# A change to a kernel

A Trainium2 kernel in raw Bass. Each change is traced through the code before it is run; then its result is given, and at the end why.

## The inputs

From the reference program:

~~~python
kernel_name = 'mk_gps_d2_gnn_r16_a771d1'
~~~

The reference program's inputs, by name, type and shape:

~~~text
x: float32 [625, 1024]
src: int32 [20000]
dst: int32 [20000]
edge_type_8: int32 [20000]
L0_gnn_weight: float32 [8, 1024, 1024]
L0_gnn_root: float32 [1024, 1024]
L0_gnn_bias: float32 [1024]
L0_gnn_w_gate: float32 [2048, 1024]
L0_gnn_b_gate: float32 [1024]
L0_mix_Wq: float32 [1024, 1024]
L0_mix_bq: float32 [1024]
L0_mix_Wk: float32 [1024, 1024]
L0_mix_bk: float32 [1024]
L0_mix_Wv: float32 [1024, 1024]
L0_mix_bv: float32 [1024]
L0_mix_Wo: float32 [1024, 1024]
L0_mix_bo: float32 [1024]
L0_ffn_q_nw: float32 [255, 1024]
L0_ffn_q_nb: float32 [255]
L0_ffn_q_w1: float32 [256, 1024, 16]
L0_ffn_q_b1: float32 [256, 16]
L0_ffn_q_w2: float32 [256, 16, 1024]
L0_ffn_q_b2: float32 [256, 1024]
L0_ffn_k_nw: float32 [255, 1024]
L0_ffn_k_nb: float32 [255]
L0_ffn_k_w1: float32 [256, 1024, 16]
L0_ffn_k_b1: float32 [256, 16]
L0_ffn_k_w2: float32 [256, 16, 1024]
L0_ffn_k_b2: float32 [256, 1024]
L0_ffn_v_nw: float32 [255, 1024]
L0_ffn_v_nb: float32 [255]
L0_ffn_v_w1: float32 [256, 1024, 16]
L0_ffn_v_b1: float32 [256, 16]
L0_ffn_v_w2: float32 [256, 16, 1024]
L0_ffn_v_b2: float32 [256, 1024]
L0_ffn_f_nw: float32 [255, 1024]
L0_ffn_f_nb: float32 [255]
L0_ffn_f_w1: float32 [256, 1024, 16]
L0_ffn_f_b1: float32 [256, 16]
L0_ffn_f_w2: float32 [256, 16, 1024]
L0_ffn_f_b2: float32 [256, 1024]
L1_gnn_W: float32 [1024, 1024]
L1_gnn_b: float32 [1024]
L1_mix_Wq: float32 [1024, 1024]
L1_mix_bq: float32 [1024]
L1_mix_Wk: float32 [1024, 1024]
L1_mix_bk: float32 [1024]
L1_mix_Wv: float32 [1024, 1024]
L1_mix_bv: float32 [1024]
L1_mix_Wo: float32 [1024, 1024]
L1_mix_bo: float32 [1024]
L1_ffn_index_b: int32 [128]
L1_ffn_index_t: int32 [128]
L1_ffn_sw1: float32 [512, 1024]
L1_ffn_sb1: float32 [512]
L1_ffn_sw2: float32 [512, 1024]
L1_ffn_sb2: float32 [512]
L1_ffn_sw3: float32 [1024, 512]
L1_ffn_sb3: float32 [1024]
L1_ffn_s_ln_g: float32 [512]
L1_ffn_s_ln_b: float32 [512]
L1_ffn_sg_w: float32 [1, 1024]
L1_ffn_sg_b: float32 [1]
L1_ffn_eg_w: float32 [8, 1024]
L1_ffn_eg_b: float32 [8]
L1_ffn_exp_bias: float32 [8]
L1_ffn_ew1: float32 [8, 512, 1024]
L1_ffn_eb1: float32 [8, 512]
L1_ffn_ew2: float32 [8, 512, 1024]
L1_ffn_eb2: float32 [8, 512]
L1_ffn_ew3: float32 [8, 1024, 512]
L1_ffn_eb3: float32 [8, 1024]
L1_ffn_sel_ln_g: float32 [512]
L1_ffn_sel_ln_b: float32 [512]
~~~

## The kernel

This version passes the check below. Parts that the changes do not touch are left out, as marked.

~~~python
from contextlib import ExitStack
import concourse.bass as bass
from concourse import mybir
F32 = mybir.dt.float32
F32R = mybir.dt.float32r
F16 = mybir.dt.float16
I32 = mybir.dt.int32
U32 = mybir.dt.uint32
U16 = mybir.dt.uint16
ALU = mybir.AluOpType
ACT = mybir.ActivationFunctionType
AX = mybir.AxisListType
# ... lines 13 to 31 left out
    def at(self, *key):
        return (None, 0) if self.counting else self.value[key]
class Engine:
# ... lines 35 to 37 left out
    def wait_ge(self, *reached):
        for sem, value in reached:
            if value and self.passed.get(sem.name, 0) < value:
                self.e.wait_ge(sem, value)
                self.passed[sem.name] = value
# ... lines 43 to 59 left out
    def register(self, name):
        if name not in self.regs:
            self.regs[name] = self.e.alloc_register(f"{self.name}_{name}")
# ... lines 63 to 66 left out
def program(nc, ctx, A, out):
    points = Points()
    at = points.at
# ... lines 70 to 95 left out
    PS = ctx.enter_context(nc.psum_tensor("PS", [128, 4096], F32))
    def bank(i, n=1):
        return PS[:, i * 512:(i + n) * 512]
# ... lines 99 to 111 left out
    iota16 = const("iota16", [128, 640], F16)
    ones16 = const("ones16", [128, 128], F16)
# ... lines 114 to 184 left out
        first, ring = [r for r in RINGS if r[0] <= i][-1]
# ... lines 186 to 194 left out
        return HIGH[TURN[part] % NHIGH]
    def low_on_gpsimd(i):
        return i in (123, 124, 125)
    def load_parts(s, to, *free):
        while s.parts < to:
            i = s.parts
            p, src = PLACE_OF[i], PART[i]
            if TENANT[i] is not None:
                s.wait_ge(at("used", TENANT[i]))
            s.wait_ge(*free, s.before(RAWS[p]))
            s.e.dma_start(RAW[p][:, 0:src.shape[-1]], src).then_inc(*s.lands(RAWS[p], "raw", i))
            s.parts += 1
    def move_rows(x, out, in_, sem, *key):
        x.e.dma_start(out[0:112], in_[0:112]).then_inc(*x.step(sem, 16, []))
        x.e.dma_start(out[112:PT], in_[112:PT]).then_inc(*x.lands(sem, *key))
    def high_parts(a, to):
        while a.parts < to:
            i = a.parts
            a.parts += 1
            if i in TURN:
                w = PART[i].shape[-1]
                a.wait_ge(at("raw", i))
                if TURN[i] >= NHIGH:
                    a.wait_ge(at("used", SPLIT[TURN[i] - NHIGH]))
                a.e.activation(high_of(i)[:, 0:w], RAW[PLACE_OF[i]][:, 0:w], ACT.Copy).then_inc(*a.step(part_high, 1, [("high", i)]))
    def low_parts(v, to):
        while v.parts < to:
            i = v.parts
            v.parts += 1
            if i in TURN and low_on_gpsimd(i) == (v.name == "gpsimd"):
                w, p = PART[i].shape[-1], PLACE_OF[i]
                signal = gpsimd_out if v.name == "gpsimd" else part_low
                v.wait_ge(at("high", i))
                if v.name == "gpsimd":
                    v.wait_ge(v.last)
                v.e.tensor_tensor(LOW[p][:, 0:w], RAW[p][:, 0:w], high_of(i)[:, 0:w], ALU.subtract).then_inc(*v.step(signal, 1, [("low", i)]))
    def rows(p, dst, xh, xl, xs, part, kts, first, last):
        wh, wl = high_of(part), LOW[PLACE_OF[part]]
        p.wait_ge(at("high", part), at("low", part))
        for j, kt in enumerate(kts):
            c = slice(512 * j, 512 * j + 512)
            p.e.matmul(dst, xh[:, kt, xs], wh[:, c], start=first and j == 0, stop=False)
            p.e.matmul(dst, xh[:, kt, xs], wl[:, c], start=False, stop=False)
            ins = p.e.matmul(dst, xl[:, kt, xs], wh[:, c], start=False, stop=last and j == len(kts) - 1)
        return ins
    def rows_tile(p, t, parts, xh, xl, b, *key, first=True, last=True):
        for j, part in enumerate(parts):
            ins = rows(p, bank(b)[0:PT, :], xh, xl, cols(t), part, (2 * j, 2 * j + 1), first and j == 0, last and j == 3)
            keys = [("used", part)] if t == TT - 1 else []
            if j == 3:
                keys.append(key)
            if keys:
                ins.then_inc(*p.marks(*keys))
    def turn_tile(p, b, x, *key):
        ps = bank(b, 2).rearrange("p (k c) -> p k c", k=8)[:, :, 0:PT]
# ... lines 250 to 255 stand in the diff
    def low_tile(v, b, hi, lo, *key):
        ps = bank(b, 2).rearrange("p (k c) -> p k c", k=8)[:, :, 0:PT]
        v.e.tensor_tensor(lo, ps, hi, ALU.subtract).then_inc(*v.mark(*key))
    def rsqrt(v, x, r, w, h, *key):
        e = v.e
        e.tensor_scalar(w.bitcast(I32), x.bitcast(I32), 1, None, op0=ALU.arith_shift_right).then_inc(*v.mark())
        shifted = v.last
        e.tensor_scalar(h, x, -0.5, None, op0=ALU.mult).then_inc(*v.mark())
        v.wait_ge(shifted)
        e.tensor_scalar(r.bitcast(I32), w.bitcast(I32), -1.0, float(0x5F3759DF), op0=ALU.mult, op1=ALU.add).then_inc(*v.mark())
        for n in range(3):
            v.wait_ge(v.last)
            if x.shape[-1] == 1:
                e.scalar_tensor_tensor(w, r, r, h, op0=ALU.mult, op1=ALU.mult).then_inc(*v.mark())
            else:
                e.tensor_tensor(w, r, r, ALU.mult).then_inc(*v.mark())
                v.wait_ge(v.last)
                e.tensor_tensor(w, w, h, ALU.mult).then_inc(*v.mark())
            v.wait_ge(v.last)
            e.scalar_tensor_tensor(r, w, 1.5, r, op0=ALU.add, op1=ALU.mult).then_inc(*v.mark(*(key if n == 2 else ())))
    def moments(v, a, b, x, ready):
        summed = []
        for t in range(a, b):
            v.wait_ge(*ready(t))
            for h in range(2):
                v.e.bn_stats(lnst[:, t, h, :], x[:, t, 512 * h:512 * h + 512]).then_inc(*v.mark())
            summed.append(v.last)
        for t in range(a, b):
            v.wait_ge(summed[t - a])
            v.e.bn_aggr(lnmv[:, t, :], lnst[:, t, :, :].rearrange("p a b -> p (a b)")).then_inc(*v.mark())
    def deviations(v, a, b):
        v.wait_ge(v.last)
        v.e.tensor_scalar(lnt[:, 0, a:b], lnmv[:, a:b, 1], EPS, None, op0=ALU.add).then_inc(*v.mark())
        v.wait_ge(v.last)
        rsqrt(v, lnt[:, 0, a:b], rstd[:, a:b], lnt[:, 1, a:b], lnt[:, 5, a:b])
    def normalize(v, t, dst, x, scale, *key):
        v.e.tensor_scalar(dst, x, lnmv[:, t, 0:1], scale[:, t:t + 1], op0=ALU.subtract, op1=ALU.mult).then_inc(*v.mark(*key))
    XTH = place("xt_high", [128, 8, NP], F32R, R0)
    XTL = place("xt_low", [128, 8, NP], F32R, R0 + 20096)
    XN = place("x_rows", [PT, TT, D], F32, P1)
    EI0 = place("edges0", [128, 3, 128], I32, P1 + 59904)
    EI1 = place("edges1", [36, 3, 128], I32, P1 + 61440)
    NB, LOOK, LOOK0 = 40, 4, 24
    tidi = place("e_tidi", [128, 2], I32, P1 + 66432)
    bsti = place("e_bsti", [128, NB], I32, P1 + 66624)
    adj = scratch("adjacency", [PT, TT, 8, 640])
    cntd = scratch("counts", [8, 640])
    adjt = scratch("adjacency_sum", [640, N])
    rootd = scratch("x_root", [N, D])
    STG = [place(f"a_stage{i}", [PT + 1, TT, 8, 64], F32, P1 + 41280 + 10240 * i) for i in range(2)]
    TMP = [place(f"tmp{i}", [PT, 512], F32, P1 + 70688 + 2048 * i) for i in range(2)]
    OHS = place("one_src", [128, 9, 640], F16, SPARE)
    OHK = place("one_key", [128, 9, 128], F16, SPARE + 11520)
    E2 = place("e_cols", [128, 164, 2], F32, SPARE + 13824)
    EC = place("e_bucket", [128, 2, LOOK, 2], F32, SPARE + 15136)
# ... lines 311 to 366 left out
    def fill_half_tensor(p, n, half):
# ... lines 368 to 375 left out
        for j in (2 * half, 2 * half + 1):
            part = w[h][j]
            ins = rows(p, bank(b)[0:PT, :], XTH, XTL, cols(t), part, (2 * j, 2 * j + 1), j == 0, j == 3)
            keys = ([("used", part)] if t == TT - 1 else []) + ([("fill", n)] if j == 3 else [])
            if keys:
                ins.then_inc(*p.marks(*keys))
    def fill_out_vector(v, n):
        of, w, h, t = FILL[n]
        if of == "k":
            v.wait_ge(at("fill", n), at("bias k", h))
            v.e.tensor_tensor(KN[:, t, 512 * h:512 * h + 512], bank(4 + n % 2)[0:PT, :], BKV[h][:, :], ALU.add).then_inc(*v.mark("fill out", n))
        elif of == "v":
            v.wait_ge(at("fill", n), at("bias v", h))
            v.e.tensor_tensor(VN[:, t, 4 * h:4 * h + 4, 0:128], bank(4 + n % 2)[0:PT, :].rearrange("p (a c) -> p a c", a=4),
                              BKV[h][:, :].rearrange("p (a c) -> p a c", a=4), ALU.add).then_inc(*v.mark("fill out", n))
    def fill_out_scalar(a, n):
        of, w, h, t = FILL[n]
        i, sl = n % 2, slice(512 * h, 512 * h + 512)
        tmp = TMP[i][:, :]
        if of == "k":
            key_features_scalar(a, KN[:, t, sl], tmp, at("fill out", n), at("k", n - 2) if n > 1 else None, "k parts", n)
        elif of == "root":
            a.wait_ge(at("fill", n), at("k", 8 + i) if n < 22 else at("root stored", n - 2))
            a.e.activation(tmp, bank(4 + i)[0:PT, :], ACT.Copy).then_inc(*a.mark("fill out", n))
    def key_features_scalar(a, dst, tmp, ready, tmp_free, *key):
        a.wait_ge(ready)
        if tmp_free:
            a.wait_ge(tmp_free)
        a.e.activation(tmp, dst, ACT.Relu, scale=-1.0).then_inc(*a.mark())
        a.wait_ge(a.last)
        a.e.activation(tmp, tmp, ACT.Exp, scale=-1.0).then_inc(*a.mark())
        a.e.activation(dst, dst, ACT.Relu).then_inc(*a.mark(*key))
    def fill_out_gpsimd(g, n):
        of, w, h, t = FILL[n]
        dst = KN[:, t, 512 * h:512 * h + 512]
        if of == "k":
            g.wait_ge(g.last, at("k parts", n))
            g.e.tensor_tensor(dst, dst, TMP[n % 2][:, :], ALU.add).then_inc(*g.mark("k", n))
        if n == 9:
            g.wait_ge(at("k", 9))
            for i in range(2):
                bias_rows(g, BKV[i][:, :], A["L0_mix_bv"][512 * i:512 * i + 512], "bias v", i)
        if of == "root":
            sl, tmp = slice(512 * h, 512 * h + 512), TMP[n % 2][:, :]
            g.wait_ge(g.last, at("fill out", n), at("bias root", h))
            g.e.tensor_tensor(tmp, tmp, BKV[h][:, :], ALU.add).then_inc(*g.mark("root rows", n))
            g.wait_ge(g.last, g.before(rsem[n % 2]))
            g.e.dma_start(rootd[t * PT:(t + 1) * PT, sl], tmp).then_inc(*g.lands(rsem[n % 2], "root stored", n))
    TURN_BANK = (6, 0, 2, 6, 0)
    def load_bounds(x, g):
        x.wait_ge(at("bounds"))
        r = [x.register(f"bound{i}") for i in range(16)]
        x.e.load(r, bnd[0:1, 16 * g:16 * g + 16])
    def start_tensor(p):
        def turn(t):
            p.wait_ge(at("ident"), at("xn", t))
            if t > 2:
                p.wait_ge(at("xl", "x", t - 3))
            turn_tile(p, TURN_BANK[t], XN[:, t, :], "turned", "x", t)
# ... lines 435 to 440 stand in the diff
        for j, part in enumerate(Wk[0]):
            if j == 3:
                turn(2)
            for n in range(2):
                p.wait_ge(at("xl", "x", n))
                ins = rows(p, bank(4 + n)[0:PT, :], XTH, XTL, cols(n), part, (2 * j, 2 * j + 1), j == 0, j == 3)
                if j == 3:
                    ins.then_inc(*p.mark("fill", n))
        turn(3)
        fill(2)
        turn(4)
        fill(3)
        e = p.e
        for h, n in enumerate(NE):
            p.wait_ge(at("edge lo", h), at("xl", "x", 4))
            e.transpose(bank(0)[0:NB, h * 128:h * 128 + n], em[0:n, h, 0, :], ident[0:n, 0:n])
            p.wait_ge(at("edge hi", h))
            e.transpose(bank(1)[0:NB, h * 128:h * 128 + n], em[0:n, h, 1, :], ident[0:n, 0:n]).then_inc(*p.mark("edge bounds", h))
            e.transpose(bank(2)[:, h * 128:h * 128 + n], ESF[0:n, h, :], ident[0:n, 0:n])
            e.transpose(bank(3)[:, h * 128:h * 128 + n], EKF[0:n, h, :], ident[0:n, 0:n]).then_inc(*p.mark("edge cols", h))
        fill(4)
        p.wait_ge(at("bucket bounds"))
        e.transpose(bank(6)[0:1, 0:NB], lohi[:, 0:1], ident[0:NB, 0:NB])
        e.transpose(bank(6)[0:1, NB:2 * NB], lohi[:, 1:2], ident[0:NB, 0:NB]).then_inc(*p.mark("bounds turned"))
        fill(5)
    def look(e, ps, i, first, last):
        for m in range(TT):
            ins = e.matmul(ps[0:PT + 1, 128 * m:128 * m + 128], OHS[:, i, PT * m + 1:PT * m + PT + 2], OHK[:, i, :],
                           start=first and m in (0, 4), stop=last, skip_group_check=True)
        return ins
    def edges_tensor(p):
        e = p.e
        rounds = p.register("round")
        e.reg_mov(rounds, 0)
        for j in range(4):
            e.sem_inc(taken[j], 1)
        for b in range(NB):
            ps = bank(2 * (b % 2), 2)
            if b % 4 == 0:
                load_bounds(p, b // 4)
            p.wait_ge(at("ones beside"), at("zeros"), at("copied", b - 2) if b > 1 else at("edges") if b else at("bucket bounds"))
            some = LOOK if b else LOOK0
            for k in range(some):
                n = first_look(b) + k
                p.wait_ge(at("one hot", n))
                look(e, ps, n % 5, k == 0, k == some - 1).then_inc(*p.mark("looked", n))
                if b == 0 and k % 4 == 3:
                    fill_half_tensor(p, *halves(12 + k // 4))
            if not points.counting:
                r = [p.register(f"bound{i}") for i in range(16)]
                with e.If_ne(r[12 + b % 4], 0):
                    with e.Fori(0, r[12 + b % 4], 4):
                        e.reg_add(rounds, rounds, 1)
                        for j in range(4):
                            e.wait_ge(made[j], rounds)
                            look(e, ps, 5 + j, False, True).then_inc(taken[j], 1)
# ... lines 497 to 557 left out
    def start_vector(v):
# ... lines 559 to 562 left out
        e.tensor_copy(iota16[:, :], ii[:, :]).then_inc(*v.mark("iota16"))
        v.wait_ge(v.last)
        e.memset(VN[:, :, :, 128:130], 1.0).then_inc(*v.mark("ones v"))
# ... lines 566 to 645 left out
    def one_hot(e, i, b, src, key):
        e.tensor_scalar(OHS[:, i, 2:628], iota16[:, 0:626], src, None, op0=ALU.is_equal)
        return e.tensor_scalar(OHK[:, i, :], iota16[:, 0:128], 128.0 * b, key, op0=ALU.add, op1=ALU.is_equal)
# ... lines 649 to 696 left out
    def choose_vector(v):
# ... lines 698 to 700 left out
        e.tensor_scalar(rev8[:, :], iota16[:, 0:8], -1.0, 8.0, op0=ALU.mult, op1=ALU.add).then_inc(*v.mark("reversed"))
# ... lines 702 to 721 left out
    def start_gpsimd(g):
# ... lines 723 to 729 left out
        e.memset(ones16[:, :], 1.0).then_inc(*g.mark("ones"))
# ... lines 731 to 733 left out
        e.memset(OHS[:, :, 0:2], 1.0).then_inc(*g.mark("ones beside"))
# ... lines 735 to 798 left out
    def mixer_buffers(p, base, wq, wo, more):
# ... lines 800 to 803 left out
        m.tmp = [place(f"q_tmp{i}_{p}", [128, 2, NH], F32, base + 45056 + 2528 * i) for i in range(2)]
        m.BQ = const(f"bias_q_{p}", [128, 8], F32)
        m.AO = [place(f"ao{i}_{p}", [PT, D], F32, base + 45056 + 4096 * i) for i in range(2)]
        m.nrm = [const(f"norm{i}_{p}", [PT, 8], F32) for i in range(2)]
# ... lines 808 to 865 left out
    def mixer_scalar(a, m, before, out_rows, beside=lambda q: None):
# ... lines 867 to 937 left out
    def mix0_tensor(p):
        mixer_tensor(p, M0, [at("xl", "x", 4), at("pads")], [at("copied", 39)],
                     [at("k", 9), at("fill out", 19), at("ones v"), at("fill out", 28), at("fill out", 29)], lambda p, h, t: None)
# ... lines 941 to 1083 left out
    def turn_sum_vector(v, j):
# ... lines 1085 to 1088 left out
        v.e.scalar_tensor_tensor(TA[:, :, :], iota16[0:PT, 0:N].rearrange("p (m c) -> p m c", m=TT), tgt[:, j:j + 1], ps,
# ... lines 1090 to 1291 left out
    def leaf_numbers(v, S, n, lf, down):
        d = down[:, 0:n, :]
        v.wait_ge(v.last)
        v.e.scalar_tensor_tensor(d, iota16[0:PT, 0:128].unsqueeze(1).to_broadcast([PT, n, 128]), 2.0, S[:, :, 127:255], op0=ALU.mult, op1=ALU.add).then_inc(*v.mark())
# ... lines 1296 to 1315 left out
    def route_ranks_tensor(p, name, n, b, bank_ok):
        e, ps = p.e, bank(b)
        p.wait_ge(at("groups", name), at("triangle"), bank_ok)
        for t in range(TT):
            for u in range(t + 1):
                e.matmul(ps[0:PT, 8 * n * t:8 * n * t + 8 * n], (tri16 if u == t else ones16)[0:PT, 0:PT], G16[:, n * u:n * u + n, :].rearrange("p f g -> p (f g)"),
                         start=u == 0, stop=u == t)
        for t in range(TT):
            ins = e.matmul(ps[0:PT, 128:128 + 8 * n], ones16[0:PT, 0:PT], G16[:, n * t:n * t + n, :].rearrange("p f g -> p (f g)"), start=t == 0, stop=t == TT - 1)
        ins.then_inc(*p.mark("ranks", name))
    def route_slots_vector(v, name, n, b):
# ... lines 1327 to 1332 left out
        for i in range(n):
            for t in range(TT):
                e.tensor_scalar(SL16[i][:, t, :], iota16[0:PT, 0:128], rank[:, n * t + i:n * t + i + 1], None, op0=ALU.is_equal).then_inc(*v.mark())
# ... lines 1336 to 1343 left out
    def route_rows_vector(v, name, fs, b):
        v.wait_ge(at("tokens", name))
        for i, f in enumerate(fs):
# ... lines 1347 to 1351 left out
            v.e.tensor_tensor(OUTI[f][:, :], tmp, o[:, 0:8], ALU.add).then_inc(*v.mark("rows", f))
    def route_more_vector(v, name, fs, lf):
# ... lines 1354 to 1359 left out
        for i, f in enumerate(fs):
# ... lines 1361 to 1367 left out
            e.tensor_scalar(cnt[:, 32:36], iota16[0:1, 1:5], 128.0, cnt[:, 24 + i:25 + i], op0=ALU.mult, op1=ALU.is_lt).then_inc(*v.mark())
# ... lines 1369 to 1373 left out
    def nodes_tensor(p):
# ... lines 1375 to 1383 left out
        def first_rows():
            ps = bank(rows_bank(0), 2).rearrange("p (k c) -> p k c", k=8)
            p.wait_ge(at("rows in", 0), at("xl", "xn1", 4))
# ... lines 1387 to 1423 left out
    def nodes_vector(v):
# ... lines 1425 to 1477 left out
        e.tensor_scalar(thr[:, :], iota16[:, 0:9], 32.0, None, op0=ALU.mult).then_inc(*v.mark())
# ... lines 1479 to 1547 left out
        def __init__(self, first, end, table, gelu, picked=(), kept=None):
            self.first, self.end, self.table, self.gelu, self.picked, self.kept = first, end, table, gelu, picked, kept
    KQV, F = Run(0, 24, xn1d, False), Run(24, 32, None, True, picked=(24, 25), kept=31)
    def rows_of_group(n):
        return (XGH[n % 2], XGL[n % 2]) if n else XG_FIRST
    def rows_bank(n):
        return 6 if n in (0, 24) else 0
    def bias_load(x, layer, n, sems):
        f, g = GROUP[n]
        raw, i = (BR1, BR2)[layer], n // 2 % 2
        src = A[f"L0_ffn_{f}_bd"] if layer == 0 else A[f"L0_ffn_{f}_b2"]
        s = sems[layer][i]
        x.wait_ge(x.before(s))
        x.e.dma_start(raw[64 * i:64 * i + 64, :], src[32 * g:32 * g + 64, :]).then_inc(*x.lands(s, "bias in", layer, n))
    def bias_turn(n, layer):
        return 2 if (n, layer) == (0, 0) else 0
    def bias_slices(layer, n):
        i = n // 2 % 2
        raw, parts = ((BR1, B1), (BR2, B2))[layer]
        here, there = slice(64 * i, 64 * i + 64), slice(64 - 64 * i, 128 - 64 * i)
        return raw[here, :], parts[here, :], parts[there, :]
    def bias_high(a, run, layer, n):
        raw, high, low = bias_slices(layer, n)
        a.wait_ge(at("bias in", layer, n))
        if n > 0:
            a.wait_ge(at("leaf h", n - 1) if layer == 0 else at("leaf y", n - 1))
        a.e.activation(high, raw, ACT.Copy).then_inc(*a.mark("bias high", layer, n))
    def bias_low(v, run, layer, n):
        raw, high, low = bias_slices(layer, n)
        v.wait_ge(at("bias high", layer, n))
        v.e.tensor_tensor(low, raw, high, ALU.subtract).then_inc(*v.mark("bias low", layer, n))
    def gather(g, run, n):
        f, group = GROUP[n]
        i = n % 2
        g.wait_ge(at("rows", f), g.before(sx[i]))
        if n > 1:
            g.wait_ge(at("turned", "g", n - 2))
        g.e.indirect_dma_start(out=XR[i][:, :], **rows_of(run.table, OUTI[f][:, group:group + 1]), bounds_check=N - 1, oob_is_err=False).then_inc(*g.lands(sx[i], "rows in", n))
    def leaves_tensor(p, run, free, within, between):
        e = p.e
        def turn(n):
            ps = bank(0, 2).rearrange("p (k c) -> p k c", k=8)
            if n in run.picked:
                pick_rest_tensor(p, n)
            elif n != run.first:
                p.wait_ge(at("rows in", n), free["rows"])
                for k in range(8):
                    ins = e.transpose(ps[:, k, :], XR[n % 2][:, 128 * k:128 * k + 128], ident[:, :])
                ins.then_inc(*p.mark("turned", "g", n))
            free["rows"] = at("xl", "g", n)
            if n != run.first or n not in run.picked:
                turn_mask(n)
        def turn_mask(n):
            p.wait_ge(at("mask", n), free["hidden"])
            e.transpose(bank(4)[:, 0:128], LM[n % 2][:, :], ident[:, :]).then_inc(*p.mark("mask turned", n))
# ... lines 1603 to 1608 stand in the diff
            if n == run.first and n in run.picked:
                turn_mask(n)
            p.wait_ge(at("mask high", n), at("bias low", 0, n - n % 2))
            e.matmul(bank(7), LMT[n % 3][:, :], B1[:, :], start=False, stop=True).then_inc(*p.mark("leaf h", n))
            free["first"] = at("gelu", n) if run.gelu else at("hidden", n)
        def turn_h(n):
            ps = bank(4).rearrange("p (k c) -> p k c", k=4)
            p.wait_ge(at("hidden", n), free["hidden"])
            for k in range(4):
                ins = e.transpose(ps[:, k, :], HM[n % 2][:, 128 * k:128 * k + 128], ident[:, :])
            ins.then_inc(*p.mark("hidden turned", n))
            free["hidden"] = at("hidden low", n)
        def second(n):
            i = n % 2
            p.wait_ge(at("hidden low", n), *free["second"])
            for k, part in enumerate(Wf2[GROUP[n]]):
                if k == 3:
                    p.wait_ge(at("raw", part), at("hidden whole", n))
                    for h in range(2):
                        c = slice(512 * h, 512 * h + 512)
                        ins = e.matmul(bank(5 + h), HTW[i][:, :], RAW[PLACE_OF[part]][:, c], start=False, stop=False)
                    ins.then_inc(*p.mark("used", part))
                    continue
                p.wait_ge(at("high", part), at("low", part))
                wh, wl = high_of(part), LOW[PLACE_OF[part]]
                for h in range(2):
                    c = slice(512 * h, 512 * h + 512)
                    e.matmul(bank(5 + h), HTH[i][:, k, :], wh[:, c], start=k == 0, stop=False)
                    e.matmul(bank(5 + h), HTH[i][:, k, :], wl[:, c], start=False, stop=False)
                    ins = e.matmul(bank(5 + h), HTL[i][:, k, :], wh[:, c], start=False, stop=False)
                ins.then_inc(*p.mark("used", part))
            p.wait_ge(at("bias low", 1, n - n % 2))
            for h in range(2):
                c = slice(512 * h, 512 * h + 512)
                ins = e.matmul(bank(5 + h), LMT[n % 3][:, :], B2[:, c], start=False, stop=True)
            ins.then_inc(*p.mark("leaf y", n))
            free["second"] = [at("y out", n)]
        turn(run.first)
        for n in range(run.first, run.end + 1):
            if n < run.end:
                first(n)
            if n + 1 < run.end:
                turn(n + 1)
            within(p, n - run.first, free)
            if n > run.first:
                second(n - 1)
            if n < run.end:
                turn_h(n)
            between(p, n - run.first, free)
    def leaves_scalar(a, run, opening, within, between, collects=lambda a, u: None):
        e = a.e
        def turn(n):
            turn_rows(n)
            if n != run.first or n not in run.picked:
                turn_mask(n)
# ... lines 1664 to 1680 left out
        if run.first not in run.picked:
# ... lines 1682 to 1717 left out
    def leaf_mask(v, n):
        f, g = GROUP[n]
        some = iota16[:, 64 * (g // 2):64 * (g // 2) + 64].unsqueeze(1).to_broadcast([128, 2, 64])
# ... lines 1721 to 1762 left out
    def clear_rows(g, n):
# ... lines 1764 to 1768 left out
        g.e.indirect_dma_start(out=yb[f], out_offset=bass.IndirectOffsetOnAxis(ap=OUTI[f][:, group:group + 1], axis=0), in_=XR[i][:, :], in_offset=None,
                               bounds_check=N - 1, oob_is_err=False).then_inc(*g.lands(sx[i], "rows cleared"))
# ... lines 1771 to 1797 left out
    chain, fetched, begun = [{f: sem(f"more_{n}_{f}") for f in FF} for n in ("step", "rows", "begun")]
# ... lines 1799 to 1855 left out
    def round_vector(f):
        ps = bank(3)
        def group(r, g):
# ... lines 1859 to 1862 left out
            for t in range(TT):
                ins = e.tensor_scalar(RS[:, t, :], iota16[0:PT, 0:128], RC[:, t:t + 1], None, op0=ALU.is_equal)
# ... lines 1865 to 1870 left out
            e.tensor_scalar(RM[:, :], iota16[:, 0:32], RV[:, 1:2], None, op0=ALU.is_equal)
# ... lines 1872 to 1920 left out
        first = "kqvf".index(fs[0])
# ... lines 1922 to 1964 left out
    rank1 = gx[:, TT:2 * TT, :]
    F.table = yd
    KQV.split_end, F.split_end = 322, 392
    def rows_free():
        return [at("logits qv", 4), at("xl", "xn1", 4)] + [at("xn1 stored", t) for t in range(TT)]
    def logits_done():
        return [at("logits qv", 4), at("right qv", 4), at("xl", "xn1", 4)] + [at("xn1 stored", t) for t in range(TT)]
    def routed_kqv():
        return [at("routed", f) for f in "kqv"]
    def used_of(parts):
        return [at("used", i) for i in parts]
    def all_stored(f):
        first = "kqvf".index(f) * 8
        return [at("y stored", first + 6), at("y stored", first + 7)]
    THIRDS = [(t, ks) for t in range(TT - 1) for ks in (range(3), range(3, 6), range(6, 8))]
    COLLECTED = [("k", t) for t in range(TT)] + [("q", t) for t in range(TT)] + [("v", 0), ("v", 1)]
    def collect(a, f, t):
        n = COLLECTED.index((f, t))
        a.wait_ge(*all_stored(f), at("right qv", 4))
        if n > 1:
            a.wait_ge(at("xl", *COLLECTED[n - 2]))
        a.wait_ge(a.before(collect_sem[n % 2]))
        move_rows(a, QA[n % 2][:, :], yb[f][t * PT:(t + 1) * PT, :], collect_sem[n % 2], "collected", f, t)
    def collected(f, t):
        return QA[COLLECTED.index((f, t)) % 2]
    def q_bank(t):
        return 0 if t else 2
    def score_tensor(p, t, ks):
        p.wait_ge(at("xl", "q", t), at("k pad"), at("exp", t - 1) if t else at("rows", "v"))
        for k in ks:
            for n, (x, w) in enumerate(((QTH, KTH), (QTH, KTL), (QTL, KTH))):
                for h in range(2):
                    ins = p.e.matmul(bank(2 + h)[0:PT, 0:NH], x[:, k, 0:PT], w[:, k, NH * h:NH * h + NH], start=k == 0 and n == 0, stop=k == 7 and n == 2)
        if ks[-1] == 7:
            ins.then_inc(*p.mark("score", t))
    def turn_collected(p, f, t, free):
        p.wait_ge(at("collected", f, t), free["rows"])
        turn_tile(p, 0, collected(f, t), "turned", f, t)
        free["rows"] = at("xl", f, t)
    def score_part_tensor(p, n, free):
        if 0 <= n < len(THIRDS):
            t, ks = THIRDS[n]
            score_tensor(p, t, ks)
            if ks[-1] == 7:
                turn_collected(p, "q", t + 1, free)
    def kqv_tensor(p):
        free = {"rows": at("right qv", 4), "hidden": at("rows", "k"), "first": at("xl", "xn1", 4), "second": [at("xl", "xn1", 3), at("xl", "xn1", 4)]}
        def within(p, u, free):
            if u == 18:
                p.wait_ge(at("collected", "q", 0), at("rows", "v"))
                turn_tile(p, q_bank(0), collected("q", 0), "turned", "q", 0)
            score_part_tensor(p, 2 * u - 37, free)
        def between(p, u, free):
            if u == 2:
                route_ranks_tensor(p, "qv", 2, 2, at("right k", 4))
# ... lines 2020 to 2025 stand in the diff
            score_part_tensor(p, 2 * u - 36, free)
        leaves_tensor(p, KQV, free, within, between)
    def turn_weights_tensor(p, t):
        b = 4 if t else 0
        ps = bank(b, 2)[0:PT, :].rearrange("p (k c) -> p k c", c=128)[:, 0:TT, 0:PT]
        p.wait_ge(at("exp", t))
        p.wait_ge(*[at("el", t - 1)] if t > 1 else [at("hidden low", 23), at("y out", 23)] if t else [at("xl", "q", 4)])
        for k in range(TT):
            ins = p.e.transpose(ps[:, k, :], E[t][:, k * PT:(k + 1) * PT], ident[0:PT, 0:PT])
        ins.then_inc(*p.mark("weights turned", t))
    def attention_bank(t):
        return 2 if t == 1 else 6
    def attend_tensor(p, t, ks):
# ... lines 2039 to 2044 stand in the diff
                for h in range(2):
                    ins = p.e.matmul(bank(b + h)[0:PT, :], x[:, k, 0:PT], v[:, k, 512 * h:512 * h + 512], start=k == 0 and n == 0, stop=k == TT - 1 and n == 2)
        if ks[-1] == TT - 1:
            ins.then_inc(*p.mark("att", t))
    def ranks_f_tensor(p, t):
        p.wait_ge(at("groups f", t), at("triangle"), at("el", 4), at("picks", t - 2) if t > 1 else at("el", 4))
        for u in range(t + 1):
            ins = p.e.matmul(ranks_bank(t)[0:PT, 0:8], (tri16 if u == t else ones16)[0:PT, 0:PT], G16[:, u, :], start=u == 0, stop=u == t)
        ins.then_inc(*p.mark("ranks f", t))
    def ranks_bank(t):
        return bank(4 + t % 2)
    def totals_f_tensor(p):
        p.wait_ge(at("groups f", 4), at("picks", 3))
        for t in range(TT):
            ins = p.e.matmul(bank(5)[0:PT, 128:136], ones16[0:PT, 0:PT], G16[:, t, :], start=t == 0, stop=t == TT - 1)
        ins.then_inc(*p.mark("totals f"))
    def pick_tensor(p, t, i):
        b = rows_bank(24 + i)
        p.wait_ge(at("picks", t), at("xl", "y", 4) if i else at("att out", 4))
        for k in range(8):
            ins = p.e.matmul(bank(b + k // 4)[:, 128 * (k % 4):128 * (k % 4) + 128], X2[:, t, 128 * k:128 * k + 128], PICK[i][:, t, :],
                             start=t == 0 and k % 4 == 0, stop=t == TT - 1, skip_group_check=True)
        if t == TT - 1:
            ins.then_inc(*p.mark("turned", "g", 24 + i))
    def pick_rest_tensor(p, n):
        if n == 25:
            for t in range(1, TT):
                pick_tensor(p, t, 1)
    def attention_tensor(p):
        def turn_y(t):
            p.wait_ge(at("att out", t), at("xl", "y", t - 1) if t else at("el", 0))
            turn_tile(p, 0, X2[:, t, :], "turned", "y", t)
        def decide_f(t):
            p.wait_ge(at("xl", "y", t), at("right f", t - 2) if t > 1 else at("att out", 1))
            node_logits(p, "f", t, bank(2 + t % 2)[0:PT, 0:256], YTH[t % 2], YTL[t % 2], slice(0, PT), "logits f", t)
        turn_weights_tensor(p, 0)
        score_tensor(p, 4, range(8))
        turn_weights_tensor(p, 1)
        p.wait_ge(at("y out", 23))
        for k in range(TT - 1):
            attend_tensor(p, 0, [k])
            attend_tensor(p, 1, [k])
        attend_tensor(p, 0, [TT - 1])
        turn_weights_tensor(p, 2)
        attend_tensor(p, 1, [TT - 1])
        turn_y(0)
        for t in range(2, TT):
            attend_tensor(p, t, range(TT))
            if t + 1 < TT:
                turn_weights_tensor(p, t + 1)
            turn_y(t - 1)
            decide_f(t - 2)
            if t > 2:
                ranks_f_tensor(p, t - 3)
        turn_y(4)
# ... lines 2100 to 2246 left out
    def attention_vector(v):
# ... lines 2248 to 2269 left out
        def picks(t):
# ... lines 2271 to 2273 left out
            for i in range(2):
                e.tensor_scalar(PICK[i][:, t, :], iota16[0:PT, 1:129], rank1[:, t, i:i + 1], None, op0=ALU.is_equal).then_inc(*v.mark(*("picks", t) if i else ()))
        def slots():
            e.tensor_reduce(rank[:, 0:TT], rank1, axis=AX.X, op=ALU.add).then_inc(*v.mark())
            v.wait_ge(v.last)
            for t in range(TT):
                e.tensor_scalar(SL16[0][:, t, :], iota16[0:PT, 1:129], rank[:, t:t + 1], None, op0=ALU.is_equal).then_inc(*v.mark())
# ... lines 2281 to 2352 left out
    def attention_sync(s):
        scored = at("score", 4)
# ... lines 2355 to 2362 left out
        s.wait_ge(scored)
# ... lines 2364 to 2367 left out
        load_parts(s, 331, scored)
# ... lines 2369 to 2380 left out
    def leaves_f_tensor(p):
        free = {"rows": at("xl", "y", 4), "hidden": at("rows", "f"), "first": at("att out", 4), "second": [at("el", 4), at("att out", 4)]}
        leaves_tensor(p, F, free, lambda p, u, free: None, lambda p, u, free: None)
# ... lines 2384 to 2392 left out
    def leaves_f_vector(v):
# ... lines 2394 to 2400 left out
        v.e.tensor_scalar(PUT[:, :], iota16[:, 0:N], slot_row[:, 0:1], None, op0=ALU.is_equal).then_inc(*v.mark("row of slot"))
# ... lines 2402 to 2429 left out
    def f_stored():
        return [at("y stored", 29), at("y stored", 30), at("rows cleared")]
    def x2_free():
        return [at("x2 normal", 4), at("xl", "x2", 4)] + [at("x2 stored", t) for t in range(TT)]
    def graph_tensor(p):
# ... lines 2435 to 2450 left out
        def gnn_half(t, half):
            if half == 0:
                p.wait_ge(at("xl", "x2", t), at("x2", 2))
            for j in (2 * half, 2 * half + 1):
                ins = rows(p, bank(t)[0:PT, :], XTH, XTL, cols(t), Wgnn[0][j], (2 * j, 2 * j + 1), j == 0, j == 3)
# ... lines 2456 to 2502 left out
    def graph_scalar(a):
# ... lines 2504 to 2517 left out
        def keys(h, ts=range(TT)):
            for t in ts:
# ... lines 2520 to 2522 left out
                key_features_scalar(a, KN[:, t, 512 * h:512 * h + 512], TMP[t % 2][:, :], at("k1 out", n), None if before is None else at("k1 rows", before), "k1 parts", n)
# ... lines 2524 to 2559 left out
    def graph_vector(v):
# ... lines 2561 to 2636 left out
        e.memset(VN[:, :, :, 128:130], 1.0).then_inc(*v.mark("ones v1"))
# ... lines 2638 to 2643 left out
    def graph_gpsimd(g):
        e = g.e
        def keys(h):
            for t in range(TT):
# ... lines 2648 to 2650 left out
                e.tensor_tensor(dst, dst, TMP[t % 2][:, :], ALU.add).then_inc(*g.mark("k1 rows", n))
# ... lines 2652 to 2691 left out
    def graph_done():
        return [at("sum", 1, 4)] + [at("acc1 stored", 1, j) for j in range(TT)] + [at("k1 rows", 9), at("v1 out", 9)]
# ... lines 2694 to 2702 left out
    def mix1_tensor(p):
# ... lines 2704 to 2709 left out
        mixer_tensor(p, M1, [at("xl", "x2", 4), at("pads 2")], [at("v1 out", 9)],
                     [at("k1 rows", 9), at("v1 out", 9), at("ones v1"), at("k1 out", 9)], head_rows)
# ... lines 2712 to 2782 left out
    ONE8 = keep_at("expert_row_of_ones", [40, 8, 128], F32R, 99904)
    H1 = [keep_at(f"expert_1{i}", [128, 512], F32, 108096 + 2048 * i) for i in range(2)]
    ZTH, ZTL = [keep_at(n, [128, 4, 128], F32R, o) for n, o in (("zt_high", 114240), ("zt_low", 116288))]
    OHM = keep_at("sel_onehot", [128, 640], F32R, 0)
    EMH, EML = [keep_at(n, [128, D], F32R, o) for n, o in (("em_high", 2560), ("em_low", 6656))]
    ER = keep_at("eb3_rows", [128, D], F32, 10752)
    SB3 = keep_at("shared_b3", [PT, D], F32, 14848)
    SO = keep_at("shared_out", [PT, TT, D], F32, 18944)
    MGB = const("gate_b", [128, 20], F32)
    sc = const("scores", [128, 10], F32)
    se = const("scores_tmp", [128, 24], F32)
    ohe = const("expert_onehot", [128, 8], F32)
    swo = const("weight_one", [128, 2], F32)
    expert = const("expert_index", [128, 1], U32)
    scl = const("token_scale", [PT, TT], F32)
    est = const("expert_stats", [128, 2, 16], F32)
    mgb_sem, wg_sem, xm_sem, eb_sem, er_sem = [sem(n) for n in ("mgb_sem", "wg_sem", "xm_sem", "eb_sem", "er_sem")]
    x3l_sem = [sem(f"x3l_sem{i}") for i in range(2)]
    EVERY = slice(0, 128)
    def x3_whole():
        return [at("o out", "L1_mix", 9)]
    def x4_done():
        return [at("x4 stored", t) for t in range(TT)] + [at("x4", 4), at("xl", "x4", 4)]
    def shared_tensor(p):
        for t in range(TT):
            p.wait_ge(at("xl", "x4", t), at("s1 out", 0) if t == 4 else at("o out", "L1_mix", (8, 9, 6, 7)[t]))
            rows_tile(p, t, Ws1, XTH, XTL, t % 4, "s1 sum", t)
            if t in (1, 2):
                turn_fourth_tensor(p, t + 2)
        for t in range(TT):
            p.wait_ge(at("s2 out", 0) if t == 4 else at("s1 out", t + 1))
            rows_tile(p, t, Ws2, XTH, XTL, (t + 1) % 4, "s2 sum", t)
            if t == 2:
                ps = bank(4, 2).rearrange("p (k c) -> p k c", k=8)
                p.wait_ge(at("chosen in"), at("xl", "x4", 4))
                for k in range(8):
                    ins = p.e.transpose(ps[:, k, :], XMR[:, 128 * k:128 * k + 128], ident[:, :])
                ins.then_inc(*p.mark("chosen turned"))
        p.wait_ge(at("chosen low"), at("chosen whole"), at("gates low"))
        for k in range(8):
            for n, (x, w) in enumerate(((XMH, WGH), (XMH, WGL), (XML, WGH))):
                ins = p.e.matmul(bank(4)[:, 0:10], x[:, k, :], w[:, k, :], start=k == 0 and n == 0, stop=k == 7 and n == 2)
        ins.then_inc(*p.mark("scores"))
    def experts_tensor(p):
        e = p.e
        def expert_rows(j, x, parts):
            b = 2 * j + x % 2
            p.wait_ge(at("expert bias"), at("s2 out", ((3, 4), (1, 2))[j][x]) if x < 2 else at("m", x - 2) if j else at("g", x - 2))
            e.matmul(bank(b), ONE8[:, x, :], EB[j][:, :], start=True, stop=False)
            for k, part in enumerate(parts):
                if part in WHOLE:
                    p.wait_ge(at("raw", part), at("chosen whole"))
                    for i in range(2):
                        ins = e.matmul(bank(b), XMW[:, 2 * k + i, :], RAW[PLACE_OF[part]][:, 512 * i:512 * i + 512], start=False, stop=k == 3 and i == 1)
                else:
                    ins = rows(p, bank(b), XMH, XML, EVERY, part, (2 * k, 2 * k + 1), False, k == 3)
# ... lines 2839 to 2844 stand in the diff
            ins.then_inc(*p.mark("z turned", x))
        def third(x):
            p.wait_ge(at("zl", x), at("xl", "x4", 3))
            for h in range(2):
                for k, part in enumerate(We3[x][h]):
                    ins = rows(p, bank(6 + h), ZTH, ZTL, EVERY, part, (2 * k, 2 * k + 1), x == 0 and k == 0, x == 7 and k == 1)
                    ins.then_inc(*p.marks(("used", part), *[("third", x, h)] if k else []))
        def turn_shared(t):
            ps = bank(5).rearrange("p (k c) -> p k c", k=4)[:, :, 0:PT]
            p.wait_ge(at("sh", t), at("shl", t - 1) if t else at("chosen low"))
            for k in range(4):
                ins = e.transpose(ps[:, k, :], S1[t][:, 128 * k:128 * k + 128], ident[0:PT, 0:PT])
            ins.then_inc(*p.mark("shared turned", t))
        def shared_3(h, t):
            b = 4 + t % 2
            p.wait_ge(at("shl", t), at("so sum", h, t - 2) if t > 1 else at("zl", 4 * h + 2) if t == 0 else at("so sum", 0, 3) if h else at("token scale"))
            for k, part in enumerate(Ws3[h]):
                ins = rows(p, bank(b)[0:PT, :], SHTH, SHTL, cols(t), part, (2 * k, 2 * k + 1), k == 0, k == 1)
                keys = ([("used", part)] if t == TT - 1 else []) + ([("s3", h, t)] if k else [])
                if keys:
                    ins.then_inc(*p.marks(*keys))
        for x in range(8):
            expert_rows(0, x, We1[x])
            if x:
                turn_z(x - 1)
            if x < 2:
                turn_shared(2 * x)
            expert_rows(1, x, We2[x])
            if x < 2:
                turn_shared(2 * x + 1)
            if x:
                third(x - 1)
            if x == 2:
                turn_shared(4)
            if x == 3:
                p.wait_ge(at("token columns"), at("shl", 4))
                for t in range(TT):
                    ins = e.matmul(bank(5)[0:PT, 2 * t:2 * t + 2], OHM[:, cols(t)].bitcast(F32), swo[:, :], start=True, stop=True)
                ins.then_inc(*p.mark("scale sums"))
            if x in (3, 7):
                for t in range(TT):
                    shared_3(x // 4, t)
        turn_z(7)
        third(7)
        for t in range(TT):
            for h in range(2):
                n = 2 * t + h
                b = n % 6
                before = [at("g", 6), at("g", 7), at("m", 6), at("m", 7), at("zl", 7), at("so sum", 1, 3)]
                p.wait_ge(at("em", h), at("out sum", n - 6) if n > 5 else before[b])
                for k, m in enumerate((EMH, EML)):
                    ins = e.matmul(bank(b)[0:PT, :], OHM[:, cols(t)], m[:, 512 * h:512 * h + 512], start=k == 0, stop=k == 1)
                ins.then_inc(*p.mark("last", n))
    def shared_scalar(a):
        e = a.e
        for t in range(TT):
# ... lines 2901 to 2917 left out
        a.wait_ge(at("scored"))
        e.activation(sc[:, :], sc[:, :], ACT.Sigmoid).then_inc(*a.mark("sigmoid"))
    def experts_scalar(a):
# ... lines 2921 to 2953 left out
        for h in range(2):
            sl = slice(512 * h, 512 * h + 512)
            a.wait_ge(at("expert rows", h), at("weights"), at("s2 sum", 4))
# ... lines 2957 to 2968 left out
    def shared_vector(v):
# ... lines 2970 to 3003 left out
        e.tensor_tensor(sc[:, :], bank(4)[:, 0:10], MGB[:, 0:10], ALU.add).then_inc(*v.mark("scored"))
# ... lines 3005 to 3031 left out
    def experts_vector(v):
# ... lines 3033 to 3039 left out
        def hidden(x):
# ... lines 3041 to 3053 left out
            e.scalar_tensor_tensor(u, ELB[:, :], ohe[:, x:x + 1], u, op0=ALU.mult, op1=ALU.add).then_inc(*v.mark("z rows", x))
# ... lines 3055 to 3063 left out
        for x in range(8):
# ... lines 3065 to 3075 left out
            if x == 2:
                low_shared(v, 4)
                v.wait_ge(at("kept"), at("s2 sum", 4))
                e.tensor_scalar(OHM[:, :], iota16[:, :], sel(6), sel(7), op0=ALU.is_equal, op1=ALU.mult).then_inc(*v.mark())
# ... lines 3080 to 3093 left out
        for h in range(2):
            sl = slice(512 * h, 512 * h + 512)
            v.wait_ge(at("third", 7, h), at("expert bias 3"))
            e.tensor_tensor(ER[:, sl], bank(6 + h), ER[:, sl], ALU.add).then_inc(*v.mark("expert rows", h))
# ... lines 3098 to 3223 left out
    for engine in (tensor, scalar, vector, gpsimd, sync):
# ... lines 3225 to 3235 left out
def lay_out(np, I):
# ... lines 3237 to 3259 left out
    for i, f in enumerate("kqvf"):
        p = f"L0_ffn_{f}_"
# ... lines 3262 to 3301 left out
~~~

## The check

Each version is built for the chip and then run in the instruction-level simulator with its race detector on. The run must end, and the outputs must be finite and agree with the reference within bounds. A version can fail by a data race, a semaphore race, a deadlock, NaN or inf, wrong values, a read of memory that it has not written, or a refusal by the build. The simulator fills memory that was never written with NaN and refuses most reads of bytes that still belong to an earlier tile.

## Change 1, to the kernel above

~~~diff
--- before.py
+++ after.py
@@ -250,6 +250,9 @@
         for k in range(8):
             ins = p.e.transpose(ps[:, k, :], x[:, k * 128:(k + 1) * 128], ident[0:PT, 0:PT])
         ins.then_inc(*p.mark(*key))
+    def stay_busy(p, b, n):
+        for _ in range(n):
+            p.e.matmul(bank(b), ones16[:, :], iota16[:, 0:512], start=True, stop=True)
     def high_tile(a, b, hi, *key):
         ps = bank(b, 2).rearrange("p (k c) -> p k c", k=8)[:, :, 0:PT]
         a.e.activation(hi, ps, ACT.Copy).then_inc(*a.mark(*key))
@@ -435,6 +438,8 @@
         def fill(n):
             fill_half_tensor(p, n, 0)
             fill_half_tensor(p, n, 1)
+        p.wait_ge(at("ones"), at("iota16"))
+        stay_busy(p, 4, 26)
         turn(0)
         turn(1)
         p.wait_ge(at("pads"))
@@ -1603,6 +1608,9 @@
             free["hidden"] = at("mask high", n)
         def first(n):
             xh, xl = rows_of_group(n)
+            if n == 0:
+                p.wait_ge(*free["second"])
+                stay_busy(p, 5, 9)
             p.wait_ge(at("xl", "g", n), free["first"])
             for j, part in enumerate(Wf1[GROUP[n]]):
                 rows(p, bank(7), xh, xl, slice(0, 128), part, (2 * j, 2 * j + 1), j == 0, False).then_inc(*p.mark("used", part))
@@ -2020,6 +2028,8 @@
             if u == 4:
                 route_tokens_tensor(p, "qv", 2, 2)
             if u == 8:
+                p.wait_ge(at("rows", "v"))
+                stay_busy(p, 2, 8)
                 more_rounds(p, "kqv", xn1d, False)
             if 10 <= u < 15:
                 turn_collected(p, "k", u - 10, free)
@@ -2039,6 +2049,8 @@
         xh, xl, b = ETH[t % 2], ETL[t % 2], attention_bank(t)
         if ks[0] == 0:
             p.wait_ge(at("el", t), (at("hidden", 23), at("exp", 4), at("att out", 0), at("att out", 2), at("att out", 3))[t])
+            if t == 0:
+                stay_busy(p, b, 10)
         for k in ks:
             p.wait_ge(at("vl", k))
             for n, (x, v) in enumerate(((xh, VH), (xh, VL), (xl, VH))):
@@ -2839,6 +2851,9 @@
                 ins.then_inc(*p.marks(("used", part), *[("expert", j, x)] if k == 3 else []))
         def turn_z(x):
             ps = bank(4).rearrange("p (k c) -> p k c", k=4)
+            if x == 0:
+                p.wait_ge(at("scored"))
+                stay_busy(p, 4, 14)
             p.wait_ge(at("z rows", x), at("so sum", x // 4, 4) if x in (3, 7) else at("zl", x - 1) if x else at("scored"))
             for k in range(4):
                 ins = e.transpose(ps[:, k, :], H1[x % 2][:, 128 * k:128 * k + 128], ident[:, :])
~~~

### Trace

1. Hunks in order.
 - New helper `stay_busy(p, b, n)`: n matmuls, `ones16` stationary [128,128], `iota16[:, 0:512]` moving, into all 128 partitions of bank b, `start=True, stop=True`, no increment.
 - `start_tensor`: wait on "ones" and "iota16", then 26 matmuls into bank 4, before `turn(0)`.
 - `leaves_tensor.first`, n == 0: wait `free["second"]`, then 9 into bank 5.
 - `kqv_tensor.between`, u == 8: wait ("rows","v"), then 8 into bank 2, before `more_rounds`.
 - `attend_tensor`, t == 0 and ks[0] == 0: 10 into bank 6.
 - `turn_z`, x == 0: wait "scored", then 14 into bank 4.

2. Are the operands legal? `iota16` is [128,640] F16 and `ones16` is [128,128] F16, both SBUF constants. K = 128, M = 128, N = 512. The output `bank(b)` is `PS[:, 512b:512b+512]` in F32, 2 KiB per partition, exactly one bank. The Trainium skill's PSUM page caps one matmul output at one bank of 512 fp32 columns, which this meets. The largest sum is 128 * 511 = 65408, finite in fp32. `ranks` matmuls already use `ones16` with a 16-bit operand, and the accumulator is fp32. No build objection shows.

3. Are the operand bytes written before the first read? `e.tensor_copy(iota16[:, :], ii[:, :])` marks "iota16", and `e.memset(ones16[:, :], 1.0)` marks "ones". Both fill the whole tensor, and the first `stay_busy` follows waits on both names. The four later sites are behind those waits on the same queue. No printed line writes either tensor again: the rest read them, down to `OHM` from `iota16[:, :]` in the expert stage.

4. Can the new first wait deadlock? "iota16" sits about five lines into `start_vector`, "ones" about eight into `start_gpsimd`. The lines ahead of them are partly left out, so a dependence on a tensor-engine result cannot be excluded by text, though nothing printed suggests one: the tensor engine's first work, `turn(0)`, waits on "ident" and `xn`, products of those same early sections. In the counting pass `at` returns `(None, 0)`, and `if value and ...` skips it before `sem.name` is touched, so the names cause no build error. No semaphore value shifts, since `stay_busy` never marks.

5. Bank 4 at the start. `TURN_BANK = (6, 0, 2, 6, 0)`, so the turns take 6-7, 0-1, 2-3, 6-7, 0-1. Bank 4's first later use is `rows(p, bank(4 + n)[0:PT, :], ..., j == 0, j == 3)` for n = 0, start set at its first matmul, which clears the bits and overwrites. Its reader waits ("fill", 0), marked after that group. The 26 matmuls precede it on the tensor queue, and matmuls complete in program order by the skill's tensor-engine page. Partitions PT..127 keep filler values, but readers of fills take `[0:PT, :]`. No other engine is seen touching bank 4 there.

6. Bank 5 in `first(0)`. In `kqv_tensor`, `free["second"]` is [("xl","xn1",3), ("xl","xn1",4)]. `second(0)` begins on bank 5 behind that list, and it also has ("hidden low", 0) ahead of it. Could that later wait have been guarding another reader of bank 5? Printed neighbours: `turn(0)` uses bank 4 for the mask, behind ("rows","k"); the group 0 rows sit in `rows_bank(0)` = 6, so 6-7; `first(0)` itself uses 7; `turn(1)` uses 0-1. Before `first(0)` the tensor queue has passed ("mask", 0) and ("rows","k"). Node-logit banks lie in left-out lines; the guards suggest 0-1 for qv ("right qv" guards rows) and 2 for k ("right k" guards `route_ranks_tensor(p, "qv", 2, 2, ...)`). Bank 5 then has only the xn1 turns as its last readers, and the wait covers them. For the F run n starts at 24, so the condition is false. The real start in `second(0)` is `start=k == 0` for both h, so filler in 5 is overwritten; bank 6 is not filled.

7. Does this new wait stall in a cycle? The xn1 lows are before `first(0)` anyway: `free["first"]` is ("xl","xn1",4), and `first_rows` waits on it too. ("xl","xn1",3) is earlier in the same chain. Nothing new is awaited in substance.

8. Bank 2 at u == 8. Earlier users: ranks "qv" at u == 2 and `route_tokens_tensor(p, "qv", 2, 2)` at u == 4. The vector reads them in `route_slots_vector` and `route_rows_vector`, the latter ending each f with `mark("rows", f)`. "v" is the last of the pair, so its mark follows both reads. `route_more_vector(v, name, fs, lf)` has no bank parameter; its body is partly left out. At u == 18 `turn_tile(p, q_bank(0), ...)` with q_bank(0) = 2 is released for this bank by ("rows","v"), the same condition. The u == 8 site comes ten steps earlier, so any other reader of bank 2 would have to be covered now: the printed `round_vector` uses bank 3, and `more_rounds` is issued after the fillers. No open group exists: the ranks and tokens groups end in stop, and the scores begin at 2u - 37 >= 0, u = 19.

9. Could ("rows","v") at u == 8 deadlock? Group 8 is q's first. `turn(8)` at n = 7 needs ("rows in", 8), whose gather waits ("rows","q"). So "rows q" is already required before u == 8, and "rows v" is the next trip of `for i, f in enumerate(fs)` after the same ("tokens", name) wait. Nothing printed in that loop needs tensor work beyond u == 4. The call with both names is in left-out lines.

10. Bank 6 in `attend_tensor(p, 0, [0])`. attention_bank(0) = 6. The waits ahead: ("el",0), ("hidden",23) for bank 7, and `p.wait_ge(at("y out", 23))` just before the loop, which releases 5-6 from `second(23)`. Only ("vl", 0) is now after the first write to the bank; V's low parts are SBUF operands, and the turns printed for k and q use 0 or 2. `attend_tensor(p, 1, [0])` goes to 2-3. The fillers run once, before k = 0, which starts bank 6 anew, so the interleaved partial sums of t = 0 are not hit: ks[0] == 0 holds only on the first call.

11. Bank 4 in `turn_z(0)`, reached at x = 1. Past contents: "chosen turned" in 4-5, read before "scores"; the scores `bank(4)[:, 0:10]`, read by the instruction that marks "scored". `expert_rows` uses 2j + x%2, 0 to 3; `turn_shared` uses 5; `third` uses 6-7; `shared_3` reaches 4-5 only at x = 3 and x = 7. "scored" was already among the waits of this call, so moving it ahead adds no cycle. The transposes then overwrite the bank's 512 columns behind ("z rows", 0), before "z turned".

12. Weighing: each filler writes a bank whose last printed reader is awaited, and each bank is restarted before its next read. The riskiest access is bank 2 at u == 8, closed by `p.wait_ge(at("rows", "v"))`; next is bank 5 at `first(0)`, closed by `p.wait_ge(*free["second"])`. The remaining doubt is a reader in omitted routing lines, which would be a PSUM race. The forecast is a pass.

Verdict before the run: it passes the check (chance of passing: 88 in 100).

### Result

The version passed the check. It also gave the right result on a Trainium2 chip.

## Why change 1 passed

A near version failed with a data race:

~~~text
PsumBankConflict: PSUM bank conflict (core 0): Activation READ(PS) and the earlier PE WRITE(PS) both use PSUM bank 7, partitions 0-31, and nothing orders them: the earlier instruction is PE instruction #6369 and engine Activation is only synchronized with PE instructions through #6359.
Prior Instruction I-9706 :  PE Matmult out=[dt.float32@PS_set+3584:[[4096, 128], [1, 512]]] in=[dt.float16@iota16_50_set:[[640, 128], [1, 512]], dt.float16@ones16_51_set:[[128, 128], [1, 128]]] start_tensor_calc=True stop_tensor_calc=True tile_size=(128, 128) tile_position=(0, 0) 
[cut]
~~~

From that version to this one:

~~~diff
--- before.py
+++ after.py
@@ -1610,6 +1610,6 @@
             xh, xl = rows_of_group(n)
             if n == 0:
-                p.wait_ge(free["first"])
-                stay_busy(p, 7, 9)
+                p.wait_ge(*free["second"])
+                stay_busy(p, 5, 9)
             p.wait_ge(at("xl", "g", n), free["first"])
             for j, part in enumerate(Wf1[GROUP[n]]):
~~~

The easiest place to break is the filler in `first(0)`, issued before `p.wait_ge(at("xl", "g", n), free["first"])`. At that moment the group 0 rows may still be in PSUM: `rows_bank(0)` is 6, and `first_rows` takes `bank(rows_bank(0), 2)`, banks 6 and 7. Only ("xl","g",0) says that their split is finished.

The near version waited for `free["first"]`, which is ("xl","xn1",4), an older event, and then wrote bank 7. Its message names a PE write at PS+3584 = 7 * 512 from `iota16` and `ones16`, PE #6369, against an Activation read of bank 7, with Activation synchronized only through #6359. The reader is likely the high split of the group 0 rows; its line is left out.

This version writes bank 5 behind `p.wait_ge(*free["second"])`, ("xl","xn1",3) and ("xl","xn1",4). That is the list `second(0)` itself uses for banks 5 and 6, and bank 5 is outside the 6-7 pair. `second(0)` later restarts bank 5 with `start=k == 0`, so no filler value survives.

The deciding rule is in the message and in the Trainium skill's PSUM page: two engines on one bank and quadrant need an ordering. The chip run gave the right result.

The trace in hindsight. The forecast was right. Step 6 decided it: it placed the group 0 rows in 6-7 and found bank 5 clear of them. It did not say that the filler precedes the ("xl","g",0) wait, the fact that makes bank 7 unsafe, and step 12 ranked bank 2 as riskier.

Step 8 is false in "the scores begin at 2u - 37 >= 0, u = 19": `between` calls `score_part_tensor(p, 2 * u - 36, free)`, so part 0 is issued at u = 18. That is still after u = 8.

Steps 4, 6, 8 and 9 leaned on left-out lines: the early sections, the node-logit and xn1 banks, and the routing calls and order. The pass settles their doubts for the simulator: no deadlock from the new waits, and no unordered reader of bank 5 or bank 2.

To carry over. When filler matmuls are added ahead of an existing wait, check that their PSUM bank holds no data whose readers only that later wait covers, including the second bank of a two-bank tile.
